# A change to a kernel

A Trainium2 kernel in raw Bass. Each change is traced through the code before it is run; then its result is given, and at the end why.

## The inputs

From the reference program:

~~~python
kernel_name = 'mk_metaformer_d1_conv_nhwc768_r2_e43b19'
~~~

The reference program's inputs, by name, type and shape:

~~~text
x: float32 [4, 32, 32, 384]
L0_conv_in_proj_w: float32 [384, 384]
L0_conv_conv_w: float32 [192, 1, 3, 3]
L0_conv_conv_b: float32 [192]
L0_conv_x_proj_w: float32 [4, 56, 192]
L0_conv_dt_projs_w: float32 [4, 192, 24]
L0_conv_dt_projs_b: float32 [4, 192]
L0_conv_A_logs: float32 [768, 16]
L0_conv_Ds: float32 [768]
L0_conv_out_norm_g: float32 [192]
L0_conv_out_norm_b: float32 [192]
L0_conv_out_proj_w: float32 [384, 192]
L0_ffn_Wg: float32 [8, 384]
L0_ffn_bg: float32 [8]
L0_ffn_W1: float32 [8, 469, 384]
L0_ffn_W2: float32 [8, 469, 384]
L0_ffn_W3: float32 [8, 384, 469]
~~~

## The kernel

This version passes the check below. Parts that the changes do not touch are left out, as marked.

~~~python
from contextlib import ExitStack
import concourse.bass as bass
from concourse import mybir
F32 = mybir.dt.float32
BF16 = mybir.dt.bfloat16
I32 = mybir.dt.int32
U32 = mybir.dt.uint32
ALU = mybir.AluOpType
ACT = mybir.ActivationFunctionType
AX_X = mybir.AxisListType.X
P = 128
NB, HH, WW, DM = 4, 32, 32, 384
L = HH * WW
DI, NS, R, ND = 192, 16, 24, 4
PAIRS = NB // 2
CG = 3
KC = DM // P
TT = L // P
HALF = 512
NE, F = 8, 469
FC = 4
TOK = NB * L
TILES = TOK // P
NT = TILES + NE
PW = WW + 2
IN_ARENA = 5
RING, B_RING, C_RING = 7, 4, 6
GROUPS_OF_PAIR = 4 * 2
MAKER = "PDADPDADPDADPDAA"
BY_SCALAR = (2, 6, 10, 14, 15)
LAST_D = 13
SCALED = {15: ((2, 0, 3),), 0: ((2, 3, 8),), 2: ((6, 0, 2),), 4: ((6, 2, 8),), 6: ((10, 0, 5),),
          8: ((10, 5, 8), (14, 0, 3)), 10: ((14, 3, 8),), 12: ((15, 0, 6),), 13: ((15, 6, 8),)}
LAG = 2
B_AHEAD = 5
LB = HALF // P
KORDER = (0, 2, 1, 3)
PREP = (0, 1, 2, 3)
IN_BANKS = 4
BY_POOL = CG - 1
ORDER = (0, BY_POOL, 1)
ROW = DM + 2
MEAN, RSTD = DM, DM + 1
MAX_LOG = 80.5
F_LAST = F - (FC - 1) * P
def build(nc, x, w_in, conv_w, conv_b, w_xd, w_dt, bias_row, a_log, d_skip, ln_g, ln_b, w_out,
          w_gate, b_gate, w1, w2, w3, sel, ident_d, half_ones, tri_d, out):
    ctx = ExitStack()
    with ctx:
        def sb(name, shape, dt=F32):
            return ctx.enter_context(nc.sbuf_tensor(name, shape, dt))
        def sem(name):
            return ctx.enter_context(nc.semaphore(name))
        def sems(*ns):
            return [sem(n) for n in ns]
        z_dram = nc.dram_tensor("z_dram", [P, CG * L], F32, kind="Internal").ap()
        bc_dram = nc.dram_tensor("bc_dram", [ND, 4 * NS, L], F32, kind="Internal").ap()
        step_dram = nc.dram_tensor("step_dram", [ND, 2, P, CG * L], F32, kind="Internal").ap()
        t_dram = nc.dram_tensor("t_dram", [TOK, ROW], F32, kind="Internal").ap()
# ... lines 60 to 76 left out
        ARENA = 51640
        arena = sb("arena", [P, ARENA])
        top = [0]
        def carve(n):
            at = top[0]
            top[0] += n
            assert top[0] <= ARENA, top[0]
            return arena[:, at:at + n]
        GL = CG * L
# ... lines 86 to 104 left out
        A = carve(ND * CG * NS).rearrange("p (k j n) -> p k j n", k=ND, j=CG)
# ... lines 106 to 113 left out
        BT = carve(ND * TT * 2 * len(BY_SCALAR)).rearrange("p (k t b n) -> p k t b n", k=ND, t=TT, b=2)
# ... lines 115 to 119 left out
        delta3, du3 = ([g3(t) for t in ts_] for ts_ in (delta, du))
        xc3, y3 = g3(xc), g3(y)
        yT3 = delta3[0]
        xnT = [arena[:, ring_at + b * GL:ring_at + (b + 1) * GL].rearrange("p (k l) -> p k l", k=KC)
# ... lines 124 to 128 left out
        ACC = [None] * CG
        ACC[BY_POOL] = acc3[:, BY_POOL, :]
        taps_at = pad_at + CG * PW * PW
        tap = [arena[:, taps_at + i * L:taps_at + (i + 1) * L] for i in range(2)]
# ... lines 133 to 135 left out
        assert taps_at + 2 * L + GL <= bc_at + (B_RING + C_RING) * HALF
        xcT3 = g3(xcT)
        E = [arena[:, b * GL:(b + 1) * GL] for b in range(2)]
        duT = arena[:, 0:CG * HALF]
# ... lines 140 to 199 left out
        psum = ctx.enter_context(nc.psum_tensor("psum", [P, 8, HALF], F32))
        bank = [psum[:, i, :] for i in range(8)]
        Yps, dups, dA = psum[:, 0:CG, :], psum[:, CG:2 * CG, :], [bank[6], bank[7]]
        ACC[ORDER[0]] = psum[:, 0:2, :].rearrange("p h n -> p (h n)")
        ACC[ORDER[-1]] = psum[:, 6:8, :].rearrange("p h n -> p (h n)")
        V3 = [psum[:, 2 + 2 * j:4 + 2 * j, :].rearrange("p h n -> p (h n)") for j in range(CG)]
        s_ident = sem("identity_loaded")
        s_const, s_setup, s_vset, s_alog = sems("const_loaded", "setup_done", "dve_setup", "a_log_clamped")
        s_x = sems("x_loaded_0", "x_loaded_1")
        s_var, s_std, s_xn, s_xTps, s_xT, s_win, s_proj, s_xh, s_z, s_zst, s_pad, s_conv, s_xc, s_xcr = sems(
            "var_ready", "std_ready", "xn_ready", "xT_in_psum", "xT_ready", "win_loaded", "proj_in_psum",
            "xh_ready", "z_ready", "z_stored", "pad_cleared", "conv_done", "xc_columns_ready",
# ... lines 212 to 230 left out
        s_xr = sems("x_again_0", "x_again_1")
        s_ops, s_t, s_tv, s_ts, s_cols, s_tn, s_tTps, s_tT, s_gps, s_gate, s_tst = sems(
            "out_in_psum", "t_ready", "t_var_ready", "t_std_ready", "row_columns", "tn_ready",
            "tnT_in_psum", "tnT_ready", "gate_in_psum", "gate_ready", "t_stored")
        s_prod, s_taps, s_vch, s_ach, s_iota = sems(
            "tap_product", "taps_summed", "dve_chain", "act_chain", "iotas_ready")
        s_wl, s_hot, s_cum, s_slot, s_tile, s_num, s_sorted, s_first = sems(
# ... lines 238 to 244 left out
        N_CONST = 12
        GROUPS = 2 * TT // 4
        STEPS = ND * 2 * NS
        def place(s):
            kk, first = s // (2 * NS), (s // NS) % 2 == 0
            return kk, s // NS, int(first == (KORDER[kk] >= 2)), s % NS, first
        def inputs_before(c, maker):
            return c // NS * MAKER.count(maker) + MAKER[:c % NS].count(maker)
        def rows_before(c):
            return c - inputs_before(c, "A")
        def states_before(c):
            return c // (2 * NS) * NS + min(c % (2 * NS), NS)
        block = ctx.enter_context(nc.Block())
        @block.sync
        def _(sp):
            def load_x(p):
                for b in range(2):
                    sp.dma_start(xin[p][b], x[2 * p + b].rearrange("(t q) c -> q t c", q=P)).then_inc(s_x[b], 16)
# ... lines 263 to 271 left out
            for p in range(PAIRS):
# ... lines 273 to 281 left out
                def store_steps(i):
                    sp.wait_ge(s_delta, CG * (ND * p + i + 1))
                    sp.dma_start(step_dram[i, 0], delta[i % 2]).then_inc(s_dst[i % 2], 16)
                    sp.wait_ge(s_du, CG * (ND * p + i + 1))
                    sp.dma_start(step_dram[i, 1], du[i % 2]).then_inc(s_dust[i % 2], 16)
                def load_steps(g):
                    kk, _, half, _, _ = place(g * NS)
                    count = 16 * (2 * p + kk // 2 + 1)
                    sp.wait_ge(s_dst[kk % 2], count)
                    sp.wait_ge(s_dust[kk % 2], count)
                    for q in range(2):
                        src = g3(step_dram[kk, q])[:, :, half * HALF:(half + 1) * HALF]
                        sp.dma_start(steps[g % 2][q], src).then_inc(s_steps[g % 2], 16)
                def load_rows(s, to, row, loaded):
                    kk, _, half, n, _ = place(s)
                    for b in range(2):
                        src = bc_dram[kk, row + NS * b + n, half * HALF:(half + 1) * HALF]
                        sp.dma_start(to[64 * b:64 * b + 64, :], src.partition_broadcast(64)).then_inc(loaded, 16)
                def load_b(s):
                    r = rows_before(STEPS * p + s)
                    before = [q for q in range(s) if MAKER[q % NS] != "A"]
                    if len(before) >= B_RING:
                        q = before[-B_RING]
                        maker = MAKER[q % NS]
                        sp.wait_ge(s_dbp if maker == "P" else s_dbv, inputs_before(STEPS * p + q + 1, maker))
                    load_rows(s, Bs[r % B_RING], 0, s_b[r % B_RING])
                def load_c(s):
                    c = STEPS * p + s
                    if s >= C_RING:
                        sp.wait_ge(s_hc, c - C_RING + 1)
                    load_rows(s, Cs[c % C_RING], 2 * NS, s_c[c % C_RING])
# ... lines 313 to 348 left out
                def x_again(b):
                    sp.dma_start(row_of[:, :, b, 0:DM],
                                 x[2 * p + b].rearrange("(t q) c -> q t c", q=P)).then_inc(s_xr[b], 16)
# ... lines 352 to 370 left out
        def _(g):
# ... lines 372 to 376 left out
            for p in range(PAIRS):
# ... lines 378 to 380 left out
                for t in range(1, 9):
                    g.wait_ge(s_prod, 9 * p + t + 1)
                    if t > 1:
                        g.wait_ge(s_taps, 8 * p + t - 1)
                    g.tensor_tensor(acc3[:, BY_POOL, :], acc3[:, BY_POOL, :], tap[t % 2], ALU.add).then_inc(s_taps, 1)
                for i, kk in enumerate(PREP):
                    if i >= 2:
                        g.wait_ge(s_dust[i % 2], 16 * (2 * p + 1))
                    for j in range(CG):
                        n, d = CG * (ND * p + i) + j + 1, delta3[i % 2][:, j, :]
                        g.wait_ge(s_delta, n)
                        g.tensor_tensor(du3[i % 2][:, j, :], d, (xc3 if kk < 2 else xcT3)[:, j, :], ALU.mult)\
                         .then_inc(s_du, 1)
                def input_of(s):
                    _, gr, _, n, _ = place(s)
                    c = STEPS * p + s
                    g.wait_ge(s_steps[gr % 2], 32 * (GROUPS_OF_PAIR // 2 * p + gr // 2 + 1))
                    r = rows_before(c)
                    g.wait_ge(s_b[r % B_RING], 32 * (r // B_RING + 1))
                    if c >= RING:
                        g.wait_ge(s_xfree, c - RING + 1)
                    g.tensor_tensor(X3[c % RING], steps[gr % 2][1], Bs[r % B_RING][:, None, :].to_broadcast([P, CG, HALF]),
                                    ALU.mult).then_inc(s_dbp, 1)
                for s in range(STEPS):
                    kk, _, _, n, first = place(s)
                    c = STEPS * p + s
                    if s == 0:
                        input_of(0)
                    if s + 2 < STEPS and MAKER[(s + 2) % NS] == "P":
                        input_of(s + 2)
                    g.wait_ge(s_c[c % C_RING], 32 * (c // C_RING + 1))
                    g.wait_ge(s_scan, CG * (c + 1))
                    if first:
                        g.wait_ge(s_state, states_before(c + 1))
                    x = X3[c % RING]
                    g.tensor_tensor(x, x, Cs[c % C_RING][:, None, :].to_broadcast([P, CG, HALF]), ALU.mult)\
                     .then_inc(s_hc, 1)
                g.wait_ge(s_zld, 16 * (p + 1))
                for h in range(2):
                    cs = slice(h * HALF, (h + 1) * HALF)
                    g.wait_ge(s_yg, 2 * CG * p + CG * h + 1)
                    for b in range(2):
                        src = slice(64 * b, 64 * b + 64)
                        ins = g.tensor_tensor(squares[p][0:64, b, cs], y3[src, 0, cs], g3(z2)[src, 0, cs], ALU.mult)
                    ins.then_inc(s_yzp, 1)
            g.wait_ge(s_ops, 16 * PAIRS)
            small_ok = dict(allow_small_or_imprecise_dtypes=True)
            g.iota(iota_n, [[1, NT]], base=0, channel_multiplier=0, **small_ok).then_inc(s_iota, 1)
            g.iota(rev, [[-1, NE]], base=NE, channel_multiplier=0, **small_ok).then_inc(s_iota, 1)
            g.iota(iota_m, [[1, P]], base=0, channel_multiplier=0, **small_ok).then_inc(s_iota, 1)
            g.iota(block_no, [[2 * TT, PAIRS], [1, TT], [TT, 2]], base=0, channel_multiplier=0, **small_ok)\
             .then_inc(s_iota, 1)
            g.wait_ge(s_iota, 5)
            g.wait_ge(s_tile, 1)
            g.tensor_tensor(number_of[:, :, 0, :], in_tile, block_no[:, :, None].to_broadcast([P, TILES, NT]),
                            ALU.mult).then_inc(s_num, 1)
            g.wait_ge(s_tst, 16 * 2 * GROUPS * PAIRS)
            g.wait_ge(s_first, 1)
            def load_rows(k, rows):
                g.indirect_dma_start(xs[k], None, t_dram, bass.IndirectOffsetOnAxis(rows, 0)).then_inc(s_xs[k], 16)
            for k in range(4):
                load_rows(k, first_rows[:, k:k + 1])
            def store_rows(n, k, more):
                g.wait_ge(s_gap, n + 1)
                g.wait_ge(s_yo, n + 1)
                g.tensor_tensor(gap[:, k:k + 1], one[:, :], one[:, :], ALU.mult).then_inc(s_gap, 1)
                g.indirect_dma_start(out, bass.IndirectOffsetOnAxis(move[:, k, 0:1], 0), yo[k % 2], None,
                                     bounds_check=TOK - 1, oob_is_err=False).then_inc(s_yst[k % 2], 16)
                if more:
                    load_rows(k, move[:, k, 1:2])
            with g.Fori(0, NT // 4 - 1) as i:
                for w in range(4):
                    store_rows(i * 4 + w, w, True)
            for w in range(4):
                store_rows(NT - 4 + w, w, False)
            for u in range(2):
                g.wait_ge(s_yst[u], 16 * (NT // 2))
        @block.scalar
        def _(a):
            count = [0]
            def own(ins):
                count[0] += 1
                ins.then_inc(s_ach, 1)
                a.wait_ge(s_ach, count[0])
            def norm_std(p, b):
                cols = slice(b * TT, (b + 1) * TT)
                a.wait_ge(s_var, 2 * p + b + 1)
                a.activation(rstd_in[:, cols], rstd_in[:, cols], ACT.Sqrt).then_inc(s_std, 1)
            def xT_out(p, qs):
                for q in qs:
                    b, k, h = q // (2 * KC), q // 2 % KC, q % 2
                    a.wait_ge(s_xTps, p * 12 + q + 1)
                    a.activation(xnT[b][:, k, h * HALF:(h + 1) * HALF], bank[q % 2], ACT.Copy).then_inc(s_xT, 1)
            for p in range(PAIRS):
                if p == 0:
                    for b in range(2):
                        norm_std(0, b)
                if p == 0:
                    xT_out(0, range(12))
                def xh_out(q):
                    j, h = ORDER[q // 2], q % 2
                    a.wait_ge(s_proj, p * 12 + q + 1)
                    a.activation(pad[:, j, 1 + 16 * h:17 + 16 * h, 1:1 + WW],
                                 bank[2 + q % IN_BANKS].rearrange("p (h w) -> p h w", w=WW), ACT.Copy).then_inc(s_xh, 1)
                def z_out(q):
                    a.wait_ge(s_proj, p * 12 + 6 + q + 1)
                    j, h = q // 2, q % 2
                    a.activation(zs3[:, j, h * HALF:(h + 1) * HALF], bank[2 + (6 + q) % IN_BANKS], ACT.Silu).then_inc(s_z, 1)
                def product(t):
                    src = pad[:, BY_POOL, t // 3:t // 3 + HH, t % 3:t % 3 + WW]
                    if t == 0:
                        a.wait_ge(s_xh, p * 6 + 4)
                        a.activation(acc3[:, BY_POOL, :].rearrange("p (h w) -> p h w", w=WW), src, ACT.Identity,
                                     bias=cb[:, BY_POOL:BY_POOL + 1], scale=cw[:, BY_POOL, 0:1]).then_inc(s_prod, 1)
                        return
                    if t >= 3:
                        a.wait_ge(s_taps, 8 * p + t - 2)
                    a.activation(tap[t % 2].rearrange("p (h w) -> p h w", w=WW), src, ACT.Copy,
                                 scale=cw[:, BY_POOL, t:t + 1]).then_inc(s_prod, 1)
                a.wait_ge(s_pad, p + 1)
                if p == 0:
                    a.wait_ge(s_const, 16 * N_CONST)
                for q in range(4):
                    xh_out(q)
                product(0)
                product(1)
                product(2)
                xh_out(4)
                xh_out(5)
                product(3)
                for q in range(5):
                    z_out(q)
                    product(4 + q)
                z_out(5)
                if p:
                    a.wait_ge(s_gps, 16 * p)
                for j in ORDER:
                    if j == BY_POOL:
                        a.wait_ge(s_taps, 8 * (p + 1))
                    else:
                        a.wait_ge(s_conv, p * (CG - 1) + j + 1)
                    if j == ORDER[-1]:
                        a.activation(xc3[:, j, :], ACC[j], ACT.Silu).then_inc(s_xcr, 1)
                    a.activation(xcT3[:, j, :].rearrange("p (w h) -> p w h", w=WW),
                                 ACC[j].rearrange("p (h w) -> p w h", w=WW), ACT.Silu).then_inc(s_xc, 1)
                    if j != ORDER[-1]:
                        a.activation(xc3[:, j, :], ACC[j], ACT.Silu).then_inc(s_xcr, 1)
                a.preload_act_table_set("natural_log_exp_and_others")
                def b_columns(i):
                    c, cols = ND * p + i, bank[0].rearrange("p (t b n) -> p t b n", t=TT, b=4)[:, :, 0:2, :]
                    a.wait_ge(s_btps, c + 1)
                    a.activation(BT[:, PREP[i], :, :, 0:4], cols[:, :, :, 2:15:4], ACT.Copy)
                    a.activation(BT[:, PREP[i], :, :, 4], cols[:, :, :, 15], ACT.Copy).then_inc(s_bt, 1)
                if p:
                    a.wait_ge(s_tst, 16 * 2 * GROUPS)
                def xd_out(i):
                    c = ND * p + i
                    if i >= 2:
                        a.wait_ge(s_vps, CG * (c - 1))
                        a.wait_ge(s_bcst[i - 2], 16 * (p + 1))
                    for w, h in enumerate((1, 0)):
                        a.wait_ge(s_xdps, 2 * c + w + 1)
                        a.activation(xd[i % 2][:, h * HALF:(h + 1) * HALF], bank[h], ACT.Identity, bias=brow)\
                         .then_inc(s_xd, 1)
                def logs(n):
                    j, par = (n - 1) % CG, (n - 1) // CG % 2
                    e = g3(E[par])[:, j, :]
                    a.wait_ge(s_e, n)
                    if n > CG * ND * p + CG:
                        a.wait_ge(s_delta, n - CG)
                    a.activation(g3(one_e)[:, j, :], e, ACT.Identity, bias=one[:, :]).then_inc(s_u, 1)
                    a.activation(g3(ln_e)[:, j, :], e, ACT.Ln, bias=one[:, :]).then_inc(s_ln, 1)
                xd_out(0)
                for i in range(ND):
                    E3 = g3(E[i % 2])
                    for j in range(CG):
                        n = CG * (ND * p + i) + j + 1
                        if i >= 2:
                            a.wait_ge(s_delta, n - 2 * CG)
                        a.wait_ge(s_vps, n)
                        a.activation(E3[:, j, :], V3[j], ACT.Abs).then_inc(s_abs, 1)
                        if j:
                            logs(n - 1)
                        else:
                            b_columns(i)
                        a.wait_ge(s_abs, n)
                        a.activation(E3[:, j, :], E3[:, j, :], ACT.Exp, scale=-1.0).then_inc(s_e, 1)
                    if i + 1 < ND:
                        xd_out(i + 1)
                    logs(n)
                if p == 0:
                    a.wait_ge(s_alog, 1)
                    own(a.activation(A, A, ACT.Exp))
                    own(a.mul(A, A, -1.0))
                def duT_out(g):
                    a.wait_ge(s_duTps, GROUPS_OF_PAIR * p + g + 1)
                    a.wait_ge(s_scaled, 2 * LB * inputs_before(STEPS * p + g * NS, "A"))
                    a.activation(duT.rearrange("p (j l) -> p j l", j=CG), dups, ACT.Copy).then_inc(s_duT, 1)
                def scale_duT(s, first, last):
                    kk, g, half, n, _ = place(s)
                    c = STEPS * p + s
                    index = inputs_before(c, "A")
                    a.wait_ge(s_duT, GROUPS_OF_PAIR * p + g + 1)
                    a.wait_ge(s_bt, ND * (p + 1))
                    if index >= 2:
                        a.wait_ge(s_inT, CG * (index - 1))
                    for t in range(first, last):
                        k, b = t // 2, t % 2
                        a.activation(blocks(scaled[index % 2])[:, :, k, b, :], blocks(duT)[:, :, k, b, :], ACT.Copy,
                                     scale=BT[:, kk, LB * half + k, b, BY_SCALAR.index(n):BY_SCALAR.index(n) + 1])\
                         .then_inc(s_scaled, 1)
                def du_to_psum(g):
                    a.wait_ge(s_steps[g % 2], 32 * (GROUPS_OF_PAIR // 2 * p + g // 2 + 1))
                    a.wait_ge(s_duT, GROUPS_OF_PAIR * p + g + 1)
                    a.activation(dups, steps[g % 2][1], ACT.Copy).then_inc(s_dups, 1)
                def exp(s, j):
                    kk, g, _, n, _ = place(s)
                    c = STEPS * p + s
                    e = CG * c + j
                    if MAKER[n] == "A":
                        if inputs_before(c, "A"):
                            last = max(q for q in range(c) if MAKER[q % NS] == "A")
                            a.wait_ge(s_scan, CG * last + j + 1)
                        a.activation(dAs[j], steps[g % 2][0][:, j, :], ACT.Exp,
                                     scale=A[:, KORDER[kk], j, n:n + 1]).then_inc(s_dAs, 1)
                        return
                    if e >= 2:
                        a.wait_ge(s_scan, e - 1)
                    a.activation(dA[e % 2], steps[g % 2][0][:, j, :], ACT.Exp,
                                 scale=A[:, KORDER[kk], j, n:n + 1]).then_inc(s_dA, 1)
                def keep_state(s):
                    kk, _, _, n, _ = place(s)
                    c = STEPS * p + s
                    at = 0 if KORDER[kk] >= 2 else HALF - 1
                    a.wait_ge(s_scan, CG * (c + 1))
                    a.activation(state[:, n, :], X3[c % RING][:, :, at], ACT.Copy).then_inc(s_state, 1)
                def y_out(g):
                    kk, _, half, _, _ = place(g * NS)
                    cs, rows = slice(half * HALF, (half + 1) * HALF), slice(16 * half, 16 * half + 16)
                    a.wait_ge(s_xfree, STEPS * p + (g + 1) * NS)
                    if kk % 2 == 0:
                        a.activation((yT3 if kk else y3)[:, :, cs], Yps, ACT.Copy).then_inc(s_yev, 1)
                        return
                    for j in range(CG):
                        to = (y3 if kk == 3 else yT3)[:, j, :].rearrange("p (v u) -> p u v", v=WW)[:, rows, :]
                        ins = a.activation(to, Yps[:, j, :].rearrange("p (u v) -> p u v", v=WW), ACT.Copy)
                    ins.then_inc(s_yev, 1)
                a.wait_ge(s_delta, CG * ND * (p + 1))
                a.wait_ge(s_dst[0], 16 * (2 * p + 2))
                for s in range(STEPS):
                    kk, g, _, n, first = place(s)
                    todo = [(g * NS + m if m > n else (g + 1) * NS + m, f, l) for m, f, l in SCALED.get(n, ())]
                    exp(s, 0)
                    exp(s, 1)
                    if s == 0:
                        duT_out(0)
                        du_to_psum(0)
# ... lines 638 to 675 left out
                for g in range(GROUPS + 1):
                    if g:
                        for q in range(4 * g - 4, 4 * g):
                            n = 16 * p + q
                            a.wait_ge(s_tTps, n + 1)
                            if q >= 2:
                                a.wait_ge(s_gps, n - 1)
                            a.activation(tnT[q % 2], bank[q % 2][:, 0:KC * P].rearrange("p (k m) -> p k m", k=KC),
                                         ACT.Copy).then_inc(s_tT, 1)
# ... lines 685 to 687 left out
            def xsT_out(n, u):
                a.wait_ge(s_eTps, n + 1)
                a.activation(xsT[u], bank[0][:, 0:KC * P].rearrange("p (k m) -> p k m", k=KC), ACT.Copy)\
                 .then_inc(s_eT, 1)
            def silu(n, u):
                a.wait_ge(s_h, n * 2 + 1)
                a.activation(act1[u], bank[1 + u][:, 0:F], ACT.Silu).then_inc(s_sil, 1)
            xsT_out(0, 0)
            xsT_out(1, 1)
            a.preload_act_table(ACT.Silu)
            with a.Fori(0, NT // 2 - 1) as i:
                for u in range(2):
                    n = i * 2 + u
                    silu(n, u)
                    xsT_out(n + 2, u)
            silu(NT - 2, 0)
            silu(NT - 1, 1)
        @block.vector
        def _(v):
            count = [0]
            def own(ins):
                count[0] += 1
                ins.then_inc(s_vch, 1)
                v.wait_ge(s_vch, count[0])
            v.memset(eps5[:, :], 1e-5)
            v.memset(one[:, :], 1.0).then_inc(s_vset, 1)
            def norm_stats(p, b):
                rows = range(b * TT, (b + 1) * TT)
                v.wait_ge(s_x[b], 16 * (p + 1))
                for q in rows:
                    ins = v.bn_stats(small_in[:, q, :], xin[p][b][:, q - b * TT, :])
                own(ins)
                for q in rows:
                    ins = v.bn_aggr(mv_in[:, q, :], small_in[:, q, :])
                own(ins)
                v.tensor_scalar(rstd_in[:, b * TT:(b + 1) * TT], mv_in[:, b * TT:(b + 1) * TT, 1], 1e-6, None,
                                ALU.add).then_inc(s_var, 1)
            def norm_rows(p, b):
                cols = slice(b * TT, (b + 1) * TT)
                v.wait_ge(s_std, 2 * p + b + 1)
                own(v.reciprocal(rstd_in[:, cols], rstd_in[:, cols]))
                for t in range(TT):
                    q = b * TT + t
                    v.tensor_scalar(xin[p][b][:, t, :], xin[p][b][:, t, :], mv_in[:, q, 0:1], rstd_in[:, q:q + 1],
                                    ALU.subtract, ALU.mult).then_inc(s_xn, 1)
            for p in range(PAIRS):
# ... lines 734 to 746 left out
                for j in range(CG - 1):
                    v.wait_ge(s_xh, p * 6 + (2 if j == 0 else 6))
                    dst = ACC[j].rearrange("p (h w) -> p h w", w=WW)
                    for t in range(9):
                        src = pad[:, j, t // 3:t // 3 + HH, t % 3:t % 3 + WW]
                        if t == 0:
                            own(v.tensor_scalar(dst, src, cw[:, j, 0:1], cb[:, j:j + 1], ALU.mult, ALU.add))
                        else:
                            ins = v.scalar_tensor_tensor(dst, src, cw[:, j, t:t + 1], dst, ALU.mult, ALU.add)
                            if t < 8:
                                own(ins)
                    ins.then_inc(s_conv, 1)
                v.wait_ge(s_xcr, CG * (p + 1))
                for i in range(ND):
                    c, par = ND * p + i, i % 2
# ... lines 762 to 775 left out
                def input_of(s):
                    _, g, _, _, _ = place(s)
                    c = STEPS * p + s
                    v.wait_ge(s_dups, GROUPS_OF_PAIR * p + g + 1)
                    r = rows_before(c)
                    v.wait_ge(s_b[r % B_RING], 32 * (r // B_RING + 1))
                    if c >= RING:
                        v.wait_ge(s_xfree, c - RING + 1)
                    v.tensor_tensor(X3[c % RING], dups, Bs[r % B_RING][:, None, :].to_broadcast([P, CG, HALF]),
                                    ALU.mult).then_inc(s_dbv, 1)
                def scans(s):
                    kk, _, _, n, first = place(s)
                    c, way = STEPS * p + s, -1 if KORDER[kk] >= 2 else 1
                    maker = MAKER[n]
                    if maker == "A":
                        if c >= RING:
                            v.wait_ge(s_xfree, c - RING + 1)
                    else:
                        v.wait_ge(s_dbp if maker == "P" else s_dbv, inputs_before(c + 1, maker))
                    if not first:
                        v.wait_ge(s_state, states_before(c - NS + 1))
                    for j in range(CG):
                        x, ring = X3[c % RING][:, j, ::way], dA[(CG * c + j) % 2][:, ::way]
                        if maker == "A":
# ... lines 800 to 802 left out
                            decay, given = dAs[j][:, ::way], ring
                        else:
                            v.wait_ge(s_dA, CG * rows_before(c) + j + 1)
                            decay, given = ring, x
                        v.tensor_tensor_scan(x, decay, given, 0.0 if first else state[:, n, j:j + 1],
                                             ALU.mult, ALU.add).then_inc(s_scan, 1)
                for s in range(STEPS):
# ... lines 810 to 823 left out
                def scale(h):
                    cs = slice(h * HALF, (h + 1) * HALF)
                    v.wait_ge(s_std2, 2 * p + h + 1)
                    own(v.reciprocal(std[:, cs], std[:, cs]))
                    v.wait_ge(s_sq, 2 * p + h + 1)
                    v.tensor_tensor(y3[:, :, cs], y3[:, :, cs], std[:, None, cs].to_broadcast([P, CG, HALF]),
                                    ALU.mult).then_inc(s_yn, 1)
                def times_z(h):
                    cs = slice(h * HALF, (h + 1) * HALF)
                    v.wait_ge(s_yg, 2 * CG * p + CG * h + 2)
                    for b in range(2):
                        src = slice(64 * b, 64 * b + 64)
                        v.tensor_tensor(squares[p][64:128, b, cs], y3[src, 1, cs], g3(z2)[src, 1, cs], ALU.mult)
                    v.wait_ge(s_yg, 2 * CG * p + CG * h + 3)
                    v.tensor_tensor(squares[p][:, 2, cs], y3[:, 2, cs], g3(z2)[:, 2, cs], ALU.mult).then_inc(s_yz, 1)
# ... lines 839 to 847 left out
                for g in range(GROUPS):
# ... lines 849 to 869 left out
                    v.tensor_copy(trow[:, cols, RSTD], rstd[:, cols]).then_inc(s_cols, 1)
                v.wait_ge(s_gps, 16 * (p + 1))
                v.tensor_tensor(gate[:, p * 2 * TT:(p + 1) * 2 * TT, :],
                                bank[2][:, 0:2 * TT * NE].rearrange("p (t e) -> p t e", e=NE),
# ... lines 874 to 910 left out
            v.tensor_scalar(number_of[:, :, 1, :], in_tile, lane[:, :], None, ALU.mult).then_inc(s_num, 1)
            own(v.tensor_tensor(cmp, iota_n[:, :, None].to_broadcast([P, NT, NE]),
                                ends[:, None, :].to_broadcast([P, NT, NE]), ALU.is_ge))
            own(v.tensor_reduce(ef, cmp, AX_X, ALU.add))
            own(v.tensor_scalar(ef, ef, float(NE - 1), None, ALU.min))
            v.tensor_copy(expert_i[:, :], ef).then_inc(s_slot, 1)
            v.wait_ge(s_sorted, 1)
            own(v.tensor_copy(parts_f, bank[5][:, 0:2 * NT]))
            own(v.scalar_tensor_tensor(number1, parts_f[:, 0:NT], float(P), parts_f[:, NT:2 * NT],
                                       ALU.mult, ALU.add))
            v.tensor_scalar(first_rows[:, :], number1[:, 0:4], -1.0, 0.0, ALU.add, ALU.max).then_inc(s_first, 1)
            own(v.tensor_scalar(is_pad, number1, 0.0, float(TOK + 1), ALU.is_equal, ALU.mult))
            v.memset(moves[:, NT - 4:NT, 1], 0.0)
            v.tensor_scalar(moves[:, 0:NT - 4, 1], number1[:, 4:NT], -1.0, 0.0, ALU.add, ALU.max)
            own(v.scalar_tensor_tensor(moves[:, :, 0], number1, -1.0, is_pad, ALU.add, ALU.add))
            def norm(n, k, f):
                v.wait_ge(s_xs[k], f * 16 + 16)
                if not (isinstance(n, int) and n < 2):
                    v.wait_ge(s_eTps, n - 1)
                v.tensor_scalar(xn[k % 2], xs[k][:, 0:DM], xs[k][:, MEAN:MEAN + 1], xs[k][:, RSTD:RSTD + 1],
                                ALU.subtract, ALU.mult).then_inc(s_xnn, 1)
            def gated(n, k):
                u = k % 2
                v.wait_ge(s_sil, n + 1)
                v.wait_ge(s_h, n * 2 + 2)
                v.tensor_tensor(hid[u], act1[u], bank[3 + u][:, 0:F], ALU.mult).then_inc(s_hid, 1)
            def hidT_out(n, k):
                u = k % 2
                v.wait_ge(s_hTps, n + 1)
                v.tensor_copy(hidT[u][:, 0:FC - 1, :],
                              bank[5][:, 0:(FC - 1) * P].rearrange("p (k m) -> p k m", k=FC - 1)).then_inc(s_hT, 1)
                v.tensor_copy(hidT[u][0:F_LAST, FC - 1, :], bank[5][0:F_LAST, (FC - 1) * P:FC * P])\
                 .then_inc(s_hT, 1)
            def y_out(n, k, stored):
                u = k % 2
                v.wait_ge(s_yps, n + 1)
                if stored is not None:
                    v.wait_ge(s_yst[u], stored * 16)
                at = slice(n, n + 1) if isinstance(n, int) else bass.ds(n, 1)
                v.tensor_scalar(move[:, k:k + 1, :], moves[:, at, :], 0.0, None, ALU.add)
                v.tensor_tensor(yo[u], bank[6 + u][:, 0:DM], xs[k][:, 0:DM], ALU.add).then_inc(s_yo, 1)
            for n in range(2):
                norm(n, n, 0)
            gated(0, 0)
            for n in (1, 2):
                norm(n + 1, n + 1, 0)
                hidT_out(n - 1, n - 1)
                gated(n, n)
                y_out(n - 1, n - 1, None)
            with v.Fori(0, (NT - 4) // 4) as i:
                for w in range(4):
                    n = i * 4 + (3 + w)
                    norm(n + 1, w, i + 1)
                    hidT_out(n - 1, (2 + w) % 4)
                    gated(n, (3 + w) % 4)
                    y_out(n - 1, (2 + w) % 4, i * 2 + (2 + w) // 2)
            hidT_out(NT - 2, 2)
            gated(NT - 1, 3)
            y_out(NT - 2, 2, (NT - 2) // 2)
            hidT_out(NT - 1, 3)
            y_out(NT - 1, 3, (NT - 1) // 2)
        @block.tensor
        def _(pe):
            pe.wait_ge(s_setup, 1)
            pe.wait_ge(s_vset, 1)
            pe.wait_ge(s_ident, 16)
            def rows_of_x(p):
                for q in range(12):
                    b, k, h = q // (2 * KC), q // 2 % KC, q % 2
                    pe.wait_ge(s_xn, p * 16 + b * TT + 4 * h + 4)
                    if q >= 2:
                        pe.wait_ge(s_xT, p * 12 + q - 1)
                    for t in range(4):
                        ins = pe.transpose(bank[q % 2][:, t * P:(t + 1) * P],
                                           xin[p][b][:, h * 4 + t, k * P:(k + 1) * P], ident[:, :])
                    ins.then_inc(s_xTps, 1)
            for p in range(PAIRS):
                if p:
                    pe.wait_ge(s_tT, 16 * p)
                else:
                    rows_of_x(0)
                pe.wait_ge(s_xT, p * 12 + 12)
                pe.wait_ge(s_win, p * 16 + 16)
                if p == 0:
                    pe.wait_ge(s_const, 16 * N_CONST)
                if p:
                    pe.wait_ge(s_gate, p)
                for g in range(12):
                    j, h = g // 2, g % 2
                    if j < CG:
                        j = ORDER[j]
                    if g >= IN_BANKS:
                        q = g - IN_BANKS
                        pe.wait_ge(s_xh if q < 6 else s_z, p * 6 + q % 6 + 1)
                    for k in range(KC):
                        for b in range(2):
                            ins = pe.matmul(bank[2 + g % IN_BANKS][64 * b:64 * b + 64, :],
                                            win[:, k, j * 64:(j + 1) * 64],
                                            xnT[b][:, k, h * HALF:(h + 1) * HALF], start=(k == 0), stop=(k == KC - 1))
                    ins.then_inc(s_proj, 1)
                pe.wait_ge(s_wprep, 32 * (p + 1))
                def xd_rows(i, halves):
                    kk, c = PREP[i], ND * p + i
                    src = xc3 if kk < 2 else xcT3
                    if i:
                        pe.wait_ge(s_xd, 2 * c)
                    def product(w, j, h):
                        return pe.matmul(bank[h], wxd[:, KORDER[kk], j, :], src[:, j, h * HALF:(h + 1) * HALF],
                                         start=(w == 0), stop=(w == CG - 1))
                    if i == 0:
                        for w, j in enumerate(ORDER):
                            pe.wait_ge(s_xcr, CG * p + w + 1)
                            for h in halves:
                                ins = product(w, j, h)
                                if w == CG - 1:
                                    ins.then_inc(s_xdps, 1)
                        return
                    for h in halves:
                        if h == 1:
                            pe.wait_ge(s_xcr if kk < 2 else s_xc, CG * (p + 1))
                        else:
                            pe.wait_ge(s_bt, c)
                        for w, j in enumerate(ORDER):
                            ins = product(w, j, h)
                        ins.then_inc(s_xdps, 1)
                def b_columns(i):
                    c = ND * p + i
                    pe.wait_ge(s_xd, 2 * c + 2)
                    for q in range(TT):
                        ins = pe.transpose(bank[0][:, q * 64:(q + 1) * 64], xd[i % 2][64:128, q * P:(q + 1) * P],
                                           ident[64:128, 64:128])
                    ins.then_inc(s_btps, 1)
                xd_rows(0, (1, 0))
                pe.wait_ge(s_z, 6 * (p + 1))
                for i in range(ND):
                    c = ND * p + i
                    pe.wait_ge(s_xd, 2 * c + 2)
                    for j in range(CG):
                        if i:
                            pe.wait_ge(s_delta, CG * (c - 1) + j + 1)
                        for h in range(2):
                            ins = pe.matmul(bank[2 + 2 * j + h], wdt[0:64, KORDER[PREP[i]], j, :],
                                            xd[i % 2][0:64, h * HALF:(h + 1) * HALF], start=True, stop=True)
                        ins.then_inc(s_vps, 1)
                        if j == 0:
                            b_columns(i)
                        elif i + 1 < ND:
                            xd_rows(i + 1, (1,) if j == 1 else (0,))
                def open_sums(s):
                    kk, g, half, _, _ = place(s)
                    cs = slice(half * HALF, (half + 1) * HALF)
                    if p or g:
                        pe.wait_ge(s_yev, GROUPS_OF_PAIR * p + g)
                    for j in range(CG):
                        lhs, src = (skipw[:, j, :], xc3) if kk == 0 else (ident[:, :], y3 if kk == 1 else yT3)
                        pe.matmul(bank[j], lhs, src[:, j, cs], start=True, stop=False, skip_group_check=True)
                def add_up(s):
                    n, c = s % NS, STEPS * p + s
                    if n == 0:
                        if s == 0:
                            pe.wait_ge(s_bt, ND * (p + 1))
                        open_sums(s)
                    pe.wait_ge(s_hc, c + 1)
                    for j in range(CG):
                        ins = pe.matmul(bank[j], ident[:, :], X3[c % RING][:, j, :],
                                        start=False, stop=(n == NS - 1), skip_group_check=True)
                    ins.then_inc(s_xfree, 1)
                pe.wait_ge(s_delta, CG * ND * (p + 1))
                pe.wait_ge(s_xd, 2 * ND * (p + 1))
                pe.wait_ge(s_skipw, 1)
                def transpose_du(g):
                    pe.wait_ge(s_steps[g % 2], 32 * (GROUPS_OF_PAIR // 2 * p + g // 2 + 1))
                    if p or g:
                        pe.wait_ge(s_dbv, inputs_before(STEPS * p + g * NS, "D"))
                    for j in range(CG):
                        for k in range(LB):
                            ins = pe.transpose(dups[:, j, k * P:(k + 1) * P], steps[g % 2][1][:, j, k * P:(k + 1) * P],
                                               ident[:, :])
                    ins.then_inc(s_duTps, 1)
                def transpose_input(s):
                    c = STEPS * p + s
                    index = inputs_before(c, "A")
                    pe.wait_ge(s_scaled, 2 * LB * (index + 1))
                    for j in range(CG):
                        e = CG * c + j
                        pe.wait_ge(s_scan, e - 1)
                        for k in range(LB):
                            at = (j * LB + k) * P
                            ins = pe.transpose(dA[e % 2][:, k * P:(k + 1) * P], scaled[index % 2][:, at:at + P],
                                               ident[:, :])
                        ins.then_inc(s_inT, 1)
                transpose_du(0)
                added = 0
                for s in range(STEPS):
                    n, g = s % NS, s // NS
                    if MAKER[n] == "A":
                        transpose_input(s)
                    if not (MAKER[n] == "A" and MAKER[(n + 1) % NS] == "A"):
                        while added <= s - LAG:
                            add_up(added)
                            added += 1
                    if n == LAST_D and g + 1 < GROUPS_OF_PAIR:
                        transpose_du(g + 1)
                while added < STEPS:
                    add_up(added)
                    added += 1
                pe.wait_ge(s_yev, GROUPS_OF_PAIR * (p + 1))
                for h in range(2):
                    for j in range(CG):
                        ins = pe.matmul(bank[h], mean_w[:, :], y3[:, j, h * HALF:(h + 1) * HALF],
                                        start=(j == 0), stop=(j == CG - 1))
                    ins.then_inc(s_mean, 1)
                for h in range(2):
                    pe.wait_ge(s_sq, 2 * p + h + 1)
                    for j in range(CG):
                        ins = pe.matmul(bank[2 + h], mean_w[:, :], squares[p][:, j, h * HALF:(h + 1) * HALF],
                                        start=(j == 0), stop=(j == CG - 1))
                    ins.then_inc(s_var2, 1)
                if p + 1 < PAIRS:
                    pe.wait_ge(s_yc, 2 * p + 2)
                    rows_of_x(p + 1)
                    pe.wait_ge(s_xT, 12 * (p + 2))
                def project(q):
                    for w in range(2):
                        if q >= 4:
                            pe.wait_ge(s_t, p * 16 + q + w - 3)
                    tokens = slice(q // 2 * P, (q // 2 + 1) * P)
                    for b in range(2):
                        pe.matmul(bank[4 + (q + b) % 4][:, 0:DM], squares[p][:, b, tokens], wout[:, 0, :],
                                  start=True, stop=False)
                    for b in range(2):
                        half = slice(64 * b, 64 * b + 64)
                        pe.matmul(bank[4 + (q + b) % 4][:, 0:DM], squares[p][half, 2, tokens], wout[half, 1, :],
                                  start=False, stop=True).then_inc(s_ops, 1)
                def rows_to_channels(q):
                    pe.wait_ge(s_tn, 16 * p + q + 1)
                    if q >= 2:
                        pe.wait_ge(s_tT, 16 * p + q - 1)
                    for k in range(KC):
                        ins = pe.transpose(bank[q % 2][:, k * P:(k + 1) * P], tn[q % 4][:, k * P:(k + 1) * P],
                                           ident[:, :])
                    ins.then_inc(s_tTps, 1)
                def gates(q):
                    pe.wait_ge(s_tT, 16 * p + q + 1)
                    for k in range(KC):
                        ins = pe.matmul(bank[2][:, q * NE:(q + 1) * NE], tnT[q % 2][:, k, :], wg[:, k, :],
                                        start=(k == 0), stop=(k == KC - 1))
                    ins.then_inc(s_gps, 1)
                for g in range(GROUPS + 1):
                    if g < GROUPS:
# ... lines 1161 to 1183 left out
            def fetch_expert(n, u):
                at = expert_i[0:1, n:n + 1] if isinstance(n, int) else expert_i[0:1, bass.ds(n, 1)]
                pe.reg_load(expert_reg[u], at)
            def expert(u):
                return pe.snap(expert_reg[u], min_val=0, max_val=NE - 1)
            def rows_T(n, u):
                pe.wait_ge(s_xnn, n + 1)
                if not (isinstance(n, int) and n == 0):
                    pe.wait_ge(s_eT, n)
                for k in range(KC):
                    ins = pe.transpose(bank[0][:, k * P:(k + 1) * P], xn[u][:, k * P:(k + 1) * P], ident[:, :])
                ins.then_inc(s_eTps, 1)
            def hidden(w, bk, n, u, e):
                if w is W1:
                    pe.wait_ge(s_eT, n + 1)
                    if not (isinstance(n, int) and n < 2):
                        pe.wait_ge(s_hid, n - 1)
                for k in range(KC):
                    ins = pe.matmul(bk[:, 0:F], xsT[u][:, k, :], w[:, k, bass.ds(e * F, F)],
                                    start=(k == 0), stop=(k == KC - 1))
                ins.then_inc(s_h, 1)
            def hidden_T(n, u):
                pe.wait_ge(s_hid, n + 1)
                if not (isinstance(n, int) and n == 0):
                    pe.wait_ge(s_hT, n * 2)
                for k in range(FC):
                    m = P if k < FC - 1 else F_LAST
                    ins = pe.transpose(bank[5][0:m, k * P:(k + 1) * P], hid[u][:, k * P:k * P + m], ident[:, :])
                ins.then_inc(s_hTps, 1)
            def down(n, u, e):
                pe.wait_ge(s_hT, n * 2 + 2)
                if not (isinstance(n, int) and n < 2):
                    pe.wait_ge(s_yo, n - 1)
                for k in range(FC):
                    m = P if k < FC - 1 else F_LAST
                    ins = pe.matmul(bank[6 + u][:, 0:DM], hidT[u][0:m, k, :], W3[0:m, k, bass.ds(e * DM, DM)],
                                    start=(k == 0), stop=(k == FC - 1))
                ins.then_inc(s_yps, 1)
            def tile_step(n, u, more=True):
                e, e_before = expert(u), expert(1 - u)
                hidden(W1, bank[1 + u], n, u, e)
                hidden_T(n - 1, 1 - u)
                hidden(W2, bank[3 + u], n, u, e)
                if more:
                    fetch_expert(n + 1, 1 - u)
                    rows_T(n + 1, 1 - u)
                down(n - 1, 1 - u, e_before)
# ... lines 1231 to 1244 left out
def kernel(**inputs):
# ... lines 1246 to 1251 left out
    def both(v):
        v = v.reshape((CG, 64) + v.shape[1:])
        v = np.moveaxis(v, 1, 0)
        return np.ascontiguousarray(np.concatenate([v, v], axis=0))
# ... lines 1256 to 1305 left out
    for name, v in arrays.items():
        feed["in_" + name] = v
        aps[name] = nc.dram_tensor("in_" + name, v.shape, mybir.dt.from_np(v.dtype), kind="ExternalInput").ap()
    out = nc.dram_tensor("out_0", (TOK, DM), F32, kind="ExternalOutput").ap()
    build(nc, **aps, out=out)
    r = _run(nc, [feed], core_ids=[0])
    return r.results[0]["out_0"].reshape(NB, HH, WW, DM)
~~~

## The check

Each version is built for the chip and then run in the instruction-level simulator with its race detector on. The run must end, and the outputs must be finite and agree with the reference within bounds. A version can fail by a data race, a semaphore race, a deadlock, NaN or inf, wrong values, a read of memory that it has not written, or a refusal by the build. The simulator fills memory that was never written with NaN and refuses most reads of bytes that still belong to an earlier tile.

## Change 1, to the kernel above

~~~diff
--- before.py
+++ after.py
@@ -497,6 +497,14 @@
                         a.wait_ge(s_taps, 8 * p + t - 2)
                     a.activation(tap[t % 2].rearrange("p (h w) -> p h w", w=WW), src, ACT.Copy,
                                  scale=cw[:, BY_POOL, t:t + 1]).then_inc(s_prod, 1)
+                def silu(j):
+                    if j == BY_POOL:
+                        a.wait_ge(s_taps, 8 * (p + 1))
+                    else:
+                        a.wait_ge(s_conv, p * (CG - 1) + j + 1)
+                    a.activation(xc3[:, j, :], ACC[j], ACT.Silu).then_inc(s_xcr, 1)
+                    a.activation(xcT3[:, j, :].rearrange("p (w h) -> p w h", w=WW),
+                                 ACC[j].rearrange("p (h w) -> p w h", w=WW), ACT.Silu).then_inc(s_xc, 1)
                 a.wait_ge(s_pad, p + 1)
                 if p == 0:
                     a.wait_ge(s_const, 16 * N_CONST)
@@ -511,20 +519,13 @@
                 for q in range(5):
                     z_out(q)
                     product(4 + q)
+                    if q == 2:
+                        if p:
+                            a.wait_ge(s_gps, 16 * p)
+                        silu(0)
                 z_out(5)
-                if p:
-                    a.wait_ge(s_gps, 16 * p)
-                for j in ORDER:
-                    if j == BY_POOL:
-                        a.wait_ge(s_taps, 8 * (p + 1))
-                    else:
-                        a.wait_ge(s_conv, p * (CG - 1) + j + 1)
-                    if j == ORDER[-1]:
-                        a.activation(xc3[:, j, :], ACC[j], ACT.Silu).then_inc(s_xcr, 1)
-                    a.activation(xcT3[:, j, :].rearrange("p (w h) -> p w h", w=WW),
-                                 ACC[j].rearrange("p (h w) -> p w h", w=WW), ACT.Silu).then_inc(s_xc, 1)
-                    if j != ORDER[-1]:
-                        a.activation(xc3[:, j, :], ACC[j], ACT.Silu).then_inc(s_xcr, 1)
+                silu(1)
+                silu(BY_POOL)
                 a.preload_act_table_set("natural_log_exp_and_others")
                 def b_columns(i):
                     c, cols = ND * p + i, bank[0].rearrange("p (t b n) -> p t b n", t=TT, b=4)[:, :, 0:2, :]
@@ -1018,7 +1019,7 @@
                         return pe.matmul(bank[h], wxd[:, KORDER[kk], j, :], src[:, j, h * HALF:(h + 1) * HALF],
                                          start=(w == 0), stop=(w == CG - 1))
                     if i == 0:
-                        for w, j in enumerate(ORDER):
+                        for w, j in enumerate((0, 1, BY_POOL)):
                             pe.wait_ge(s_xcr, CG * p + w + 1)
                             for h in halves:
                                 ins = product(w, j, h)
@@ -1030,7 +1031,7 @@
                             pe.wait_ge(s_xcr if kk < 2 else s_xc, CG * (p + 1))
                         else:
                             pe.wait_ge(s_bt, c)
-                        for w, j in enumerate(ORDER):
+                        for w, j in enumerate((0, 1, BY_POOL)):
                             ins = product(w, j, h)
                         ins.then_inc(s_xdps, 1)
                 def b_columns(i):
~~~

### Trace

1. The hunks in order.
 - Scalar, new `silu(j)`: wait on `s_taps` or `s_conv`, then write `xc3[:, j, :]` with `s_xcr`, then write `xcT3[:, j, :]` with `s_xc`. Both activations read `ACC[j]`.
 - Scalar, z loop: at q = 2, `a.wait_ge(s_gps, 16 * p)` if p, then `silu(0)`.
 - Scalar, after `z_out(5)`: the `for j in ORDER` block becomes `silu(1)` and `silu(BY_POOL)`.
 - Tensor, `xd_rows`, i == 0: channel order (0, 1, 2) instead of (0, 2, 1).
 - Tensor, `xd_rows`, i > 0: the same order change.

2. Where each `ACC[j]` lies. `BY_POOL = CG - 1` is 2 and `ORDER` is (0, 2, 1). `ACC[ORDER[0]]`, which is `ACC[0]`, is `psum[:, 0:2, :]`, banks 0 and 1. `ACC[ORDER[-1]]`, which is `ACC[1]`, is banks 6 and 7. `ACC[2]` is `acc3` in SBUF. The new function reads the same buffers through ScalarE, which may read both PSUM and SBUF. The shapes are those of the removed lines.

3. Can the earlier `silu(0)` deadlock? For p = 0 it needs `s_conv >= 1`. Vector's first conv waits for `s_xh >= 2`, which Scalar gives with `xh_out(0)` and `xh_out(1)`, well before. The conv over j = 0 then runs on Vector with its own chain and asks nothing more of Scalar in the printed lines. For p = 1 it needs `s_conv >= 3`, with `s_xh >= 8`, likewise earlier. The moved wait `s_gps >= 16` is met by the gates of pair 0, issued by Tensor before the projections of pair 1 that `z_out(0)` already needed. No cycle here.

4. Can Tensor's projections stall behind it? At g = 11, q = 7, the wait is on `s_z >= 6p + 2`. Scalar gives that with `z_out(1)`, before `silu(0)`. All twelve groups can therefore issue, and `z_out(3)` to `z_out(5)` find their `s_proj` counts. This closes.

5. Counting the channel order. Scalar now raises `s_xcr` to 3p + 1 for j = 0, 3p + 2 for j = 1 and 3p + 3 for j = 2. Tensor's loop has w = 0, 1, 2 with j = 0, 1, 2 and waits for `CG * p + w + 1`. For p = 0 the waits 1, 2, 3 cover channels 0, 1, 2; for p = 1 the waits 4, 5, 6 do. Each read of `xc3` has its writer. For i > 0 the waits are on full counts, and the start and stop flags follow w, so the sum is over the same three terms.

6. Does the earlier write of `xc3[:, 0]` and `xcT3[:, 0]` land on bytes still read? The removed block also wrote channel 0 while Vector could be summing channel 1 from `pad` and GpSimd could be reading `tap` and `acc3`, since it waited only for `s_conv` there. What is new is overlap with projection groups 9 to 11, which read `win` and `xnT`. `xnT` is at `ring_at`; the places of `xc`, `xcT` and `win` are in lines left out, so this stays undecided.

7. The order of the two activations inside each channel has changed. Removed lines, for j = 0: the xcT3 activation came first, with `.then_inc(s_xc, 1)`. Then `if j != ORDER[-1]:` issued the xc3 activation with `.then_inc(s_xcr, 1)`. So `s_xcr = 3p + 1` was raised by the last read of `ACC[0]`. New lines, for every j: the xc3 activation comes first with `s_xcr`, and the xcT3 activation follows with `s_xc`. Now `s_xcr = 3p + 1` is raised while one read of banks 0 and 1 is still to come. Who takes those banks over on that count?

8. Tensor calls `xd_rows(0, (1, 0))`. At w = 0 it does `pe.wait_ge(s_xcr, CG * p + w + 1)`, that is 1 for p = 0, then `pe.matmul(bank[h], ...)` with h = 1 and then h = 0, `start=True`. These write banks 1 and 0 over all 512 columns. At p = 0, Scalar completes xc3[0], `s_xcr` becomes 1, and Scalar starts xcT3[0], reading `ACC[0]` in banks 0 and 1 in all 1024 columns. Tensor, released by the same 1, writes bank 1 and then bank 0.

9. Does another wait order them? Tensor's waits before this point are `s_proj`'s own predecessors: `s_xh`, `s_z` up to 6p + 2, and `s_wprep >= 32 * (p + 1)`. The `s_z` value comes from `z_out(1)`, before `silu(0)` on Scalar. `s_wprep` counts a weight preparation whose lines are left out; its name gives no reason to depend on xcT3[0]. `pe.wait_ge(s_z, 6 * (p + 1))` would follow xcT3[0], since `z_out(5)` is later on Scalar's queue, but it stands after `xd_rows(0, (1, 0))`. `s_xc` is waited on only in `xd_rows` for i > 0. Nothing printed closes the gap.

10. Does the timing make the overlap real? Scalar runs `silu(0)` after `z_out(2)`, when Tensor needs only `z_out(1)` to issue its last group, so Tensor can be waiting on `s_xcr`. The Trainium skill's PSUM page says a TensorE write and a ScalarE read in one bank and quadrant at once raise a collision. It also says the chip does not arbitrate them. Even without a same-cycle hit, the matmul could overwrite the conv sum before xcT3[0] has read it.

11. The remaining channels. For j = 1, banks 6 and 7 have the same order as before, xc3 first; their next writers are Scalar's own exponentials, behind both reads. For j = 2, `acc3` is in SBUF and is not written by `xd_rows`. Neither adds a fault.

12. Weighing. The counts, the channel order and progress all hold. The fault is the swapped pair for channel 0: the release count for banks 0 and 1 now comes one read too early. The unordered pair exists for both p and should be met first in pair 0, as Tensor's write to bank 1 or 0 against Scalar's read of `ACC[0]`. Wrong values would be a consequence, but the race detector should report first. The doubt left is the unseen `s_wprep` lines. The forecast is a data race on PSUM.

Verdict before the run: it fails with a data race (chance of passing: 5 in 100).

### Result

The version failed with a data race.

~~~text
PsumBankConflict: PSUM bank conflict (core 0): PE WRITE(psum) and the earlier Activation READ(psum) both use PSUM bank 1, partitions 0-31, and nothing orders them: the earlier instruction is Activation instruction #32 and engine PE is only synchronized with Activation instructions through #31.
Prior Instruction I-2976 : ACT Activation out=[dt.float32@arena_set+20992:[[51640, 128], [1, 1024]]] in=[dt.float32@psum_set:[[4096, 128], [1, 32], [32, 32]], 0, 1, 0] func=ActivationFunctionType.Silu  update:S[xc_columns_ready]++1
Current Instruction I-10335 :  PE Matmult wait:S[xc_rows_ready]>=1 out=[dt.float32@psum_set+512:[[4096, 128], [1, 512]]] in=[dt.float32@arena_set+47136:[[51640, 128], [1, 512]], dt.float32@arena_set+43552:[[51640, 128], [1, 128]]] start_tensor_calc=True stop_tensor_calc=False tile_size=(128, 128) tile_position=(0, 0) 
~~~

## Trying a fix

Steps 7 to 9 found it: Activation #32 is the `xcT3` activation of channel 0, and PE, released by `xc_rows_ready` 1, knows only #31, the `xc3` one. The repair must raise that count after the last read of `ACC[0]`; channel 2 needs likewise for `acc3`.

~~~diff
--- before.py
+++ after.py
@@ -498,4 +498,7 @@
                     a.activation(tap[t % 2].rearrange("p (h w) -> p h w", w=WW), src, ACT.Copy,
                                  scale=cw[:, BY_POOL, t:t + 1]).then_inc(s_prod, 1)
+                def transposed(j):
+                    a.activation(xcT3[:, j, :].rearrange("p (w h) -> p w h", w=WW),
+                                 ACC[j].rearrange("p (h w) -> p w h", w=WW), ACT.Silu).then_inc(s_xc, 1)
                 def silu(j):
                     if j == BY_POOL:
@@ -503,7 +506,7 @@
                     else:
                         a.wait_ge(s_conv, p * (CG - 1) + j + 1)
+                    if j != ORDER[-1]:
+                        transposed(j)
                     a.activation(xc3[:, j, :], ACC[j], ACT.Silu).then_inc(s_xcr, 1)
-                    a.activation(xcT3[:, j, :].rearrange("p (w h) -> p w h", w=WW),
-                                 ACC[j].rearrange("p (h w) -> p w h", w=WW), ACT.Silu).then_inc(s_xc, 1)
                 a.wait_ge(s_pad, p + 1)
                 if p == 0:
@@ -527,4 +530,5 @@
                 silu(1)
                 silu(BY_POOL)
+                transposed(ORDER[-1])
                 a.preload_act_table_set("natural_log_exp_and_others")
                 def b_columns(i):
~~~

The first `s_xcr` count now follows both reads of `ACC[0]`, and the third follows both reads of `acc3`. The transposed channel 1 comes last, so a full `s_xc` still covers every activation, as in the passing kernel. Both totals stay three per pair, and Tensor's order 0, 1, 2 matches. The remaining risk is the early write of channel 0 over bytes that the last projections read, whose places are partly left out; it seems small. Chance of passing: 85 in 100.

The patched version passed the check.

The patch cures the fault: both reads of `ACC[0]` now precede the first `s_xcr` count, and the early `silu(0)` stays. The run passed in the simulator; the patched version was not run on a chip. It gives up the `xc3`-first order for channels 0 and 2. That "channel 2 needs likewise" is a guess at left-out lines: no printed writer takes over `acc3` on that count. The "must" of the try is too strict: a wait of Tensor for `s_xc >= CG * p + 1` before the first matmul of `xd_rows(0, (1, 0))` would order the same pair.

## Why change 1 failed

The deciding rule is in the Trainium skill's PSUM page: accesses of two engines to one bank and quadrant must be ordered by a semaphore. Before the change, `xcT3` ahead of `xc3` under `if j != ORDER[-1]` gave that order. A chip is exposed too: the page gives `PSUM_COLLISION` and wrong read data for an overlap, and a `start=True` matmul may also overwrite sums not yet read.

The trace in hindsight. Steps 7 and 8 decided it. Step 7's opening sentence is too wide: for j = 1 the removed block already issued `xc3` first, as step 11 says, so the order changed only for channels 0 and 2. Step 9 left `s_wprep` open because its lines are left out, and the message settles that it orders nothing here. Its list of Tensor's waits is not complete: `s_xT`, `s_win` and others also stand there, but before the first projection, whose count Scalar needs ahead of `silu(0)`, so they cannot order that later read.

Step 11 is false where it says of banks 6 and 7 that "their next writers are Scalar's own exponentials". `V3[2]` is `psum[:, 6:8, :]`, and Tensor writes `bank[2 + 2 * j + h]` with j = 2, banks 6 and 7, before any `exp`. Those matmuls are held by `pe.wait_ge(s_xd, 2 * c + 2)`, whose increments Scalar issues after all the Silus, so no fault follows, in the patched version either.

Step 6 stayed undecided on left-out arena lines. The patched version keeps the early `silu(0)`, and its check reported nothing there.

To carry over. When two reads of one PSUM region on an engine are reordered and each raises its own semaphore, check that what the next engine waits for before it writes those banks still covers the last read, for each channel whose order changed.
